# A change to a kernel

A Trainium2 kernel in raw Bass. Each change is traced through the code before it is run; then its result is given, and at the end why.

## The inputs

The reference program's inputs, by name, type and shape:

~~~text
x: float32 [4, 1024, 512]
ctx_1024: float32 [4, 1024, 512]
itok_BxS_8_8191: int32 [4, 1024]
itok_BxS2_1_8191: int32 [4, 1024]
mask_BxSxS2_if1: int32 [4, 1024, 1024]
g_xattn: float32 [1]
g_ffn: float32 [1]
L0_xattn_W_q: float32 [512, 512]
L0_xattn_W_k: float32 [512, 512]
L0_xattn_W_v: float32 [512, 512]
L0_xattn_W_o: float32 [512, 512]
L0_ffn_gamma_light: float32 [512]
L0_ffn_wq_light: float32 [512, 512]
L0_ffn_wkv_light: float32 [512, 1024]
L0_ffn_wo_light: float32 [512, 512]
L0_ffn_q_routing_token: float32 [512]
L0_ffn_kv_routing_token: float32 [512]
L0_ffn_gamma_heavy: float32 [512]
L0_ffn_wq_heavy: float32 [512, 512]
L0_ffn_wkv_heavy: float32 [1024, 512]
L0_ffn_wo_heavy: float32 [512, 512]
~~~

## The kernel

This version passes the check below. Parts that the changes do not touch are left out, as marked.

~~~python
from contextlib import ExitStack
import numpy as np
import concourse.bass as bass
from concourse import mybir
F32 = mybir.dt.float32
F16 = mybir.dt.float16
I32 = mybir.dt.int32
ALU = mybir.AluOpType
ACT = mybir.ActivationFunctionType
AX = mybir.AxisListType
P = 128
B, S, D = 4, 1024, 512
NT = S // P
KT = D // P
XH, XD = 16, D // 16
GH = P // XD
NG = XH // GH
FH, FD = 8, D // 8
HP = FH // 2
NQ = 512
# ... lines 21 to 31 left out
    def sb(self, name, shape, dt=F32):
        return self.ctx.enter_context(self.nc.sbuf_tensor(f"{self.phase}_{name}", shape, dt))
    def ps(self, name, shape, dt=F32):
        return self.ctx.enter_context(self.nc.psum_tensor(f"{self.phase}_{name}", shape, dt))
    def sem(self, name):
        return self.ctx.enter_context(self.nc.semaphore(f"{self.phase}_{name}"))
def prime(eng, *sems):
    for sem in sems:
        eng.sem_inc(sem, 1)
def after(eng, sem, count):
    eng.wait_ge(sem, count + 1)
def alone(eng, passed):
    eng.sem_inc(passed, 1)
class Chain:
    def __init__(self, eng, sem, base=0):
        self.eng, self.sem, self.base, self.n = eng, sem, base, 0
# ... lines 48 to 53 left out
def prepare_weights(nc, t, keep):
    with ExitStack() as ctx:
# ... lines 56 to 71 left out
        stored = m.sem("stored")
# ... lines 73 to 124 left out
        def _(act):
# ... lines 126 to 133 left out
            for n in range(N_TURN):
# ... lines 135 to 137 left out
                if which >= 4:
                    act.activation(dst, tp[:, n % 2].rearrange("p o c -> p (o c)"), ACT.Copy,
                                   scale=gam[:, 1, kt:kt + 1]).then_inc(copied, 1)
# ... lines 141 to 173 left out
def cross_attention(nc, t, keep, batches=B):
    with ExitStack() as ctx:
# ... lines 176 to 179 left out
        prob = m.sb("prob", [P, 3, S])
        prob_t = m.sb("prob_t", [P, 2, GH, NT, 2 * P])
        attn_t = m.sb("attn_t", [P, NG, S])
        w_qk = m.sb("w_qk", [P, 2, KT, P])
        w_v = m.sb("w_v", [P, KT, P])
        part = m.sb("part", [P, 2, S], F16)
        q_stack = m.sb("q_stack", [P, 2, GH, S], F16)
        k_stack = m.sb("k_stack", [P, 2, GH, S], F16)
        v_g = m.sb("v_g", [P, NT, P])
        neg_max = m.sb("neg_max", [P, NT * GH])
        row_sum = m.sb("row_sum", [P, NT * GH])
        den = m.sb("den", [P, 2, GH])
        inv = m.sb("inv", [P, 2, GH])
# ... lines 193 to 210 left out
        score_ps = m.ps("score_ps", [P, 2, S])
        turn_ps = m.ps("turn_ps", [P, 2, KT, P])
        attn_ps = m.ps("attn_ps", [P, 512])
        spare_ps = m.ps("spare_ps", [P, 512])
# ... lines 215 to 217 left out
        w_qk_in, w_v_in, w_o_in = m.sem("w_qk_in"), m.sem("w_v_in"), m.sem("w_o_in")
        dve_did, pool_did = m.sem("dve_did"), m.sem("pool_did")
        turned, turned_out = m.sem("turned"), m.sem("turned_out")
        qk_made, v_made = m.sem("qk_made"), m.sem("v_made")
        high_done, low_done, v_out = m.sem("high_done"), m.sem("low_done"), m.sem("v_out")
        scored, biased, exped = m.sem("scored"), m.sem("biased"), m.sem("exped")
        turn_a, turn_b, out_a, out_b = m.sem("turn_a"), m.sem("turn_b"), m.sem("out_a"), m.sem("out_b")
        den_made, inverted, widened = m.sem("den_made"), m.sem("inverted"), m.sem("widened")
        den_turned, den_out = m.sem("den_turned"), m.sem("den_out")
        attended, normed = m.sem("attended"), m.sem("normed")
        projected, x1_made = m.sem("projected"), m.sem("x1_made")
        passed = m.sem("passed")
        block = ctx.enter_context(nc.Block())
        STEPS = NT * GH
        ALL = NG * STEPS
        PER_PAIR = 2 * GH
        GP = STEPS // PER_PAIR
        PAIRS = ALL // PER_PAIR
        QK_PARTS = NG * 4
        V_PARTS = NG * 2
        LN_MARKS = 3 * NT + 1
        TO_END = LN_MARKS + 2 + 2 * NT
        TO_SQUARES = TO_END + LN_MARKS + NT + 1
        DVE_BATCH = TO_SQUARES + 2 * NT + 1 + NT
        POOL_BATCH = 3
        TURNS = 3 * NT
        WINDOWS = [("v", 0), ("v", 1), ("k", 0), ("k", 1), None, ("q", 0), ("q", 1), None]
        WINDOW_AT = (3, 6)
        ATTEND_AT = {1: (0, 3), 2: (3, 6), 5: (6, NT)}
        def window_of(n, stage):
            for w, at in enumerate(WINDOW_AT):
                first = n - stage
                if first >= 0 and first % PER_PAIR == at:
                    g, pair = divmod(first // PER_PAIR, GP)
                    kind = WINDOWS[2 * pair + w]
                    if kind and (kind[0] == "v" or g + 1 < NG):
                        return (g + (kind[0] != "v"), *kind)
            return None
        def qk_part(g, kind, c):
            return 4 * g + 2 * (kind == "q") + c
        @block.sync
        def _(sp):
            def load_qk(g):
                sp.dma_start(w_qk[:], t["xattn_wt"][g, 0:2].rearrange("i p k o -> p i k o")).then_inc(w_qk_in, 16)
            def load_v(g):
                sp.dma_start(w_v[:], t["xattn_wt"][g, 2]).then_inc(w_v_in, 16)
            def stack_up(b, g, kind, c):
                sp.wait_ge(high_done, b * QK_PARTS + qk_part(g, kind, c) + 1)
                after(sp, low_done, b * QK_PARTS + qk_part(g, kind, c) + 1)
                cols = slice(0, S) if kind == "k" else slice(c * 512, (c + 1) * 512)
                for r in range(4):
                    for j in range(GH):
                        which = r // 2 if kind == "k" else r % 2
                        stack = k_stack if kind == "k" else q_stack
                        sp.dma_start(stack[r * XD:(r + 1) * XD, g % 2, j, cols],
                                     part[j * XD:(j + 1) * XD, which, cols]
                                     ).then_inc(k_in if kind == "k" else q_in[c], 16)
            with sp.Fori(0, batches) as b:
                load_qk(0)
                load_v(0)
                sp.dma_start(cs, t["ctx_1024"][bass.ds(b, 1)].rearrange("a (t p) d -> p (a t) d", p=P)).then_inc(c_in, 16)
                sp.dma_start(xs, t["x"][bass.ds(b, 1)].rearrange("a (t p) d -> p (a t) d", p=P)).then_inc(x_in, 16)
                sp.dma_start(kpos_i, t["itok_BxS2_1_8191"][bass.ds(b, 1)].to_broadcast([P, S])).then_inc(pos_in, 16)
                sp.dma_start(pos_i[:], t["itok_BxS_8_8191"][bass.ds(b, 1)].rearrange("a (t p) -> p (a t)", p=P),
                             allow_slow_non_contiguous=True).then_inc(pos_in, 16)
                sp.dma_start(mask, t["mask_BxSxS2_if1"][bass.ds(b, 1)].rearrange("a (t p) s -> p (a t) s", p=P)
                             ).then_inc(mask_in, 16)
                stack_up(b, 0, "k", 1)
                stack_up(b, 0, "q", 0)
                stack_up(b, 0, "q", 1)
                for g in range(NG):
                    if g + 1 < NG:
                        sp.wait_ge(qk_made, b * QK_PARTS + 4 * g + 4)
                        load_qk(g + 1)
                        sp.wait_ge(v_made, b * V_PARTS + 2 * g + 2)
                        load_v(g + 1)
                        stack_up(b, g + 1, "k", 1)
                        stack_up(b, g + 1, "q", 0)
                        stack_up(b, g + 1, "q", 1)
                after(sp, attended, (b + 1) * PAIRS)
                sp.dma_start(xs, t["x"][bass.ds(b, 1)].rearrange("a (t p) d -> p (a t) d", p=P)).then_inc(x_again, 16)
                sp.dma_start(wo_t, t["xattn_wo_t"]).then_inc(w_o_in, 16)
                for i, n in enumerate(("L0_ffn_q_routing_token", "L0_ffn_kv_routing_token")):
                    sp.dma_start(tokens[:, i], t[n].rearrange("(a n) -> a n", a=1).to_broadcast([P, D])
                                 ).then_inc(w_o_in, 16)
                sp.wait_ge(dve_did, (b + 1) * DVE_BATCH)
                sp.dma_start(t["x1"][bass.ds(b, 1)].rearrange("a (t p) d -> p (a t) d", p=P), cs).then_inc(out_stored, 16)
                sp.dma_start(t["yn"][bass.ds(b, 1)].rearrange("a (t p) d -> p (a t) d", p=P), xs).then_inc(out_stored, 16)
                after(sp, turned_out, (b + 1) * TURNS)
                sp.dma_start(t["yn_t"][bass.ds(b, 1)].rearrange("a p k s -> p (a k) s"), xn_t[:]).then_inc(out_stored, 16)
                sp.wait_ge(out_stored, (b + 1) * 48)
                alone(sp, passed)
        @block.gpsimd
        def _(pool):
            prime(pool, widened)
            with pool.Fori(0, batches) as b:
                def power(slot, at):
                    pool.wait_ge(dve_did, b * DVE_BATCH + at)
# ... lines 316 to 318 left out
                for q in range(NG * NT):
                    pool.wait_ge(exped, b * ALL + (q + 1) * GH)
                    alone(pool, passed)
                    cols = q % NT * GH
                    nc.gpsimd.tensor_scalar(den[:, q % 2], row_sum[:, cols:cols + GH], 1.0, 1.0,
                                            ALU.add, ALU.mult).then_inc(den_made, 1)
                    after(pool, den_turned, b * NG * NT + max(q - 1, 0))
                    pool.wait_ge(inverted, b * NG * NT + q + 1)
                    alone(pool, passed)
                    nc.gpsimd.tensor_scalar(den_wide[:, q % 2],
                                            inv[:, q % 2].unsqueeze(2).to_broadcast([P, GH, XD]), 1.0, 1.0,
                                            ALU.mult, ALU.mult).then_inc(widened, 1)
# ... lines 331 to 333 left out
        def _(act):
            prime(act, turned_out, out_a, den_out)
            with act.Fori(0, batches) as b:
                def turn_out(first, dst):
                    for i in range(NT):
                        act.wait_ge(turned, b * TURNS + first + i + 1)
                        act.activation(dst[:, :, i * P:(i + 1) * P], turn_ps[:, i % 2], ACT.Copy).then_inc(turned_out, 1)
                def high(g, kind, c, src):
                    act.wait_ge(qk_made, b * QK_PARTS + qk_part(g, kind, c) + 1)
                    if kind == "q" and c == 0:
                        act.wait_ge(k_in, (b * NG + g + 1) * 256)
                    elif kind == "k" and c == 0:
                        if g:
                            for h in range(2):
                                act.wait_ge(q_in[h], (b * NG + g) * 256)
                        else:
                            after(act, scored, b * ALL)
                    act.activation(part[:, 0, c * 512:(c + 1) * 512], src, ACT.Copy).then_inc(high_done, 1)
                def expo(n):
                    after(act, biased, b * ALL + n + 1)
                    s = n % STEPS
                    act.activation(prob[:, n % 3], prob[:, n % 3], ACT.Exp, scale=-1.0, bias=neg_max[:, s:s + 1],
                                   accum_out=row_sum[:, s:s + 1]).then_inc(exped, 1)
                def inverse_out(pair):
                    after(act, den_turned, b * NG * NT + 2 * pair + 2)
                    after(act, normed, b * PAIRS + pair)
                    act.activation(den_t[:], spare_ps[:, 0:2 * P], ACT.Copy).then_inc(den_out, 1)
# ... lines 361 to 365 left out
                for n in range(ALL):
# ... lines 367 to 372 left out
                    half = n // GH % 2
# ... lines 374 to 388 left out
        def _(dve):
            prime(dve, normed, biased, x1_made, out_b, low_done)
            with dve.Fori(0, batches) as b:
# ... lines 392 to 405 left out
                def low(g, kind, c, src):
                    dve.wait_ge(high_done, b * QK_PARTS + qk_part(g, kind, c) + 1)
                    cols = slice(c * 512, (c + 1) * 512)
                    dve.tensor_tensor(part[:, 1, cols], src, part[:, 0, cols], ALU.subtract).then_inc(low_done, 1)
                def bias(n):
                    g, s = divmod(n, STEPS)
                    qt, j = divmod(s, GH)
# ... lines 413 to 416 left out
                    dve.tensor_tensor_reduce(out=prob[:, n % 3], in0=dist[:, qt], in1=score_ps[:, n % 2],
                                             scale=keep["slopes"][:, g * GH + j:g * GH + j + 1], scalar=3.0e38,
                                             op0=ALU.add, op1=ALU.min,
                                             accum_out=neg_max[:, s:s + 1]).then_inc(biased, 1)
                def invert(q):
                    dve.wait_ge(den_made, b * NG * NT + q + 1)
                    after(dve, widened, b * NG * NT + max(q - 1, 0))
                    dve.reciprocal(inv[:, q % 2], den[:, q % 2]).then_inc(inverted, 1)
                def norm(pair):
                    g, at = divmod(pair, GP)
                    after(dve, attended, b * PAIRS + pair + 1)
                    after(dve, den_out, b * PAIRS + pair + 1)
                    dve.tensor_tensor(attn_t[:, g, at * 2 * P:(at + 1) * 2 * P], attn_ps[:, 0:2 * P], den_t[:],
                                      ALU.mult).then_inc(normed, 1)
# ... lines 431 to 502 left out
                def project(g, kind, c, out, k):
                    w, src = (1, ctx_t) if kind == "k" else (0, xn_t)
                    ins = pe.matmul(out, w_qk[:, w, k], src[:, k, c * 512:(c + 1) * 512], start=k == 0, stop=k == KT - 1)
                    if k == KT - 1:
                        ins.then_inc(qk_made, 1)
                def fill(w, stage):
                    g, kind, c = w
                    if stage == 0:
                        if kind == "v":
                            after(pe, low_done, b * QK_PARTS + 4 * g + 4)
                            pe.wait_ge(w_v_in, (b * NG + g + 1) * 16)
                            if c:
                                pe.wait_ge(v_out, b * V_PARTS + 2 * g + 1)
                        else:
                            pe.wait_ge(v_out, b * V_PARTS + 2 * g)
                            after(pe, low_done, b * QK_PARTS + qk_part(g, kind, c))
                            pe.wait_ge(w_qk_in, (b * NG + g + 1) * 16)
                        after(pe, den_out, b * PAIRS + done_pairs[0])
                    if kind == "v":
                        for i in range(2):
                            i += 2 * stage
                            for k in range(KT):
                                ins = pe.matmul(spare_ps[:, i * P:(i + 1) * P], ctx_t[:, k, (4 * c + i) * P:(4 * c + i + 1) * P],
                                                w_v[:, k], start=k == 0, stop=k == KT - 1)
                        if stage:
                            ins.then_inc(v_made, 1)
                    else:
                        for k in range(2):
                            project(g, kind, c, spare_ps[:], 2 * stage + k)
                def score(n):
                    g, s = divmod(n, STEPS)
                    qt, j = divmod(s, GH)
                    if n >= 2:
                        after(pe, biased, b * ALL + n - 1)
                    if s == 0:
                        pe.wait_ge(k_in, (b * NG + g + 1) * 256)
                        pe.wait_ge(q_in[0], (b * NG + g + 1) * 256)
                    if s == STEPS // 2:
                        pe.wait_ge(q_in[1], (b * NG + g + 1) * 256)
                    for c in range(2):
                        ins = pe.matmul(score_ps[:, n % 2, c * 512:(c + 1) * 512], q_stack[:, g % 2, j, qt * P:(qt + 1) * P],
                                        k_stack[:, g % 2, j, c * 512:(c + 1) * 512], start=True, stop=True)
                    ins.then_inc(scored, 1)
# ... lines 546 to 551 left out
                def attend(pair, first, last):
                    if first == 0:
                        after(pe, out_a, b * ALL + (pair + 1) * PER_PAIR)
                        after(pe, out_b, b * ALL + (pair + 1) * PER_PAIR)
                        after(pe, normed, b * PAIRS + pair)
                        if pair % GP == 0:
                            pe.wait_ge(v_out, b * V_PARTS + (pair // GP) * 2 + 2)
                    for k in range(first, last):
                        for j in range(GH):
                            ins = pe.matmul(attn_ps[j * XD:(j + 1) * XD, 0:2 * P], v_g[:, k, j * XD:(j + 1) * XD],
                                            prob_t[:, pair % 2, j, k], start=k == 0, stop=k == NT - 1)
                    if last == NT:
                        ins.then_inc(attended, 1)
# ... lines 565 to 627 left out
        y_t = m.sb("y_t", [P, 2, KT, D])
# ... lines 629 to 631 left out
        prob = m.sb("prob", [P, 2, 2, HP, P])
        prob_t = m.sb("prob_t", [P, 2, 2, HP, P])
        attn_t = m.sb("attn_t", [P, 2, HP, P])
        top = m.sb("top", [P, 2, FH])
        total = m.sb("total", [P, 2, FH])
        inv = m.sb("inv", [P, 2, FH])
        score_ps = m.ps("score_ps", [P, 2, HP, P])
        turn_ps = m.ps("turn_ps", [P, 2, HP, P])
        attn_ps = m.ps("attn_ps", [P, HP, P])
        proj_ps = m.ps("proj_ps", [P, 2, D])
        w_in, stored, passed = m.sem("w_in"), m.sem("stored"), m.sem("passed")
        y_in = [m.sem(f"y_in{half}") for half in range(2)]
        x_in = [m.sem(f"x_in{half}") for half in range(2)]
        projected, proj_out = m.sem("projected"), m.sem("proj_out")
        scored, topped, shifted, exped = m.sem("scored"), m.sem("topped"), m.sem("shifted"), m.sem("exped")
        summed, inverted, scaled = m.sem("summed"), m.sem("inverted"), m.sem("scaled")
        turned, turned_out, attended, attn_out = m.sem("turned"), m.sem("turned_out"), m.sem("attended"), m.sem("attn_out")
# ... lines 649 to 787 left out
def route(nc, t, keep):
    with ExitStack() as ctx:
        m = Memory(nc, ctx, "r")
        G = 2 * B
# ... lines 792 to 802 left out
        score = m.sb("score", [P, G, NT])
# ... lines 804 to 811 left out
        rows = m.sb("rows", [P, 2, NT, D])
        sum_ps = m.ps("sum_ps", [P, 512])
        turn_ps = m.ps("turn_ps", [P, 512])
        dve_did, act_did, pe_did, pool_did = m.sem("dve_did"), m.sem("act_did"), m.sem("pe_did"), m.sem("pool_did")
        exped, summed, added, logged = m.sem("exped"), m.sem("summed"), m.sem("added"), m.sem("logged")
        step_did = m.sem("step_did")
        score_out, scores_in, rows_in, scattered = m.sem("score_out"), m.sem("scores_in"), [m.sem(f"rows_in{b}") for b in range(B)], [m.sem(f"scattered{b}") for b in range(B)]
        shifted, renewed, scored, ranked = m.sem("shifted"), m.sem("renewed"), m.sem("scored"), m.sem("ranked")
# ... lines 820 to 892 left out
        def _(act):
            with act.Fori(0, N) as i:
                act.wait_ge(step_did, i * 4 + 3)
                act.activation(e[:], x[:], ACT.Exp).then_inc(exped, 1)
# ... lines 897 to 899 left out
            act.activation(score[:], x[:], ACT.Exp).then_inc(scored, 1)
        @block.tensor
        def _(pe):
            with pe.Fori(0, N) as i:
                pe.wait_ge(summed, i + 1)
                pe.matmul(sum_ps[:, 0:G], keep["ones"][:], part_sum[:], start=True, stop=True).then_inc(added, 1)
            pe.wait_ge(scored, 1)
            pe.transpose(turn_ps[0:B * NT, 0:P], score[:, 0:B].rearrange("p b t -> p (b t)"), keep["ident"][:]
                         ).then_inc(pe_did, 1)
        @block.gpsimd
        def _(pool):
            pool.wait_ge(dve_did, 6)
            nc.gpsimd.partition_all_reduce(s_max[:], part_max[:], P, bass.bass_isa.ReduceOp.max).then_inc(pool_did, 1)
            pool.wait_ge(ranked, 1)
            for b in range(B):
                pool.wait_ge(rows_in[b], 16)
                for i in range(NT):
                    nc.gpsimd.indirect_dma_start(
                        t["q_rows"], bass.IndirectOffsetOnAxis(keep["place"][:, b, i:i + 1], 0),
                        rows[:, b % 2, i], None, bounds_check=B * NQ - 1, oob_is_err=False).then_inc(scattered[b], 16)
            for b in range(B):
                pool.wait_ge(scattered[b], 16 * NT)
        @block.sync
        def _(sp):
            for b in range(2):
                sp.dma_start(rows[:, b], t["yn"][b].rearrange("(t p) d -> p t d", p=P)).then_inc(rows_in[b], 16)
            sp.wait_ge(dve_did, 12)
            sp.dma_start(t["scores"], score_rows[:]).then_inc(score_out, 16)
            sp.wait_ge(score_out, 16)
            sp.dma_start(all_scores[:], t["scores"].unsqueeze(0).to_broadcast([P, B * NT, P])).then_inc(scores_in, 16)
            for b in range(2, B):
                sp.wait_ge(scattered[b - 2], 16 * NT)
                sp.dma_start(rows[:, b % 2], t["yn"][b].rearrange("(t p) d -> p t d", p=P)).then_inc(rows_in[b], 16)
def heavy_attention(nc, t, keep):
    with ExitStack() as ctx:
        m = Memory(nc, ctx, "h")
        QT = NQ // P
# ... lines 937 to 1002 stand in the diff
                sp.wait_ge(stored, (b + 1) * 16)
                alone(sp, passed)
        @block.gpsimd
# ... lines 1006 to 1114 stand in the diff
                    for k in range(KT):
                        ins = pe.transpose(turn_ps[:, i % 2, k], q_rows[:, i, k * P:(k + 1) * P], keep["ident"][:])
                    ins.then_inc(rows_turned, 1)
# ... lines 1118 to 1189 stand in the diff
                    for k in range(HP):
                        ins = pe.matmul(score_ps[:, i % 2, 0:D], attn_t[:, k, i * P:(i + 1) * P], w_o[:, k],
                                        start=k == 0, stop=k == HP - 1)
                    ins.then_inc(projected, 1)
def combine(nc, t, keep):
    with ExitStack() as ctx:
        m = Memory(nc, ctx, "c")
        mid = m.sb("mid", [P, B, NT, D])
        routed = m.sb("routed", [P, B, NT, D])
        mid_in = [m.sem(f"mid_in{b}") for b in range(B)]
        cleared = m.sem("cleared")
        gathered = [m.sem(f"gathered{b}") for b in range(B)]
        added, stored = m.sem("added"), m.sem("stored")
        block = ctx.enter_context(nc.Block())
        @block.sync
        def _(sp):
            for b in range(B):
                sp.dma_start(mid[:, b], t["mid"][b].rearrange("(t p) d -> p t d", p=P)).then_inc(mid_in[b], 16)
            for b in range(B):
                sp.wait_ge(added, (b + 1) * NT)
                sp.dma_start(t["out"][b].rearrange("(t p) d -> p t d", p=P), mid[:, b]).then_inc(stored, 16)
            sp.wait_ge(stored, B * 16)
        @block.gpsimd
        def _(pool):
            for b in range(B):
                pool.wait_ge(cleared, b + 1)
                for i in range(NT):
                    nc.gpsimd.indirect_dma_start(
                        routed[:, b, i], None, t["h_rows"], bass.IndirectOffsetOnAxis(keep["place"][:, b, i:i + 1], 0),
                        bounds_check=B * NQ - 1, oob_is_err=False).then_inc(gathered[b], 16)
        @block.vector
        def _(dve):
            for b in range(B):
                dve.memset(routed[:, b], 0.0).then_inc(cleared, 1)
            for b in range(B):
                dve.wait_ge(mid_in[b], 16)
                dve.wait_ge(gathered[b], 16 * NT)
                for i in range(NT):
                    dve.scalar_tensor_tensor(mid[:, b, i], routed[:, b, i], keep["q_gate"][:, b, i:i + 1], mid[:, b, i],
                                             ALU.mult, ALU.add).then_inc(added, 1)
def build(nc, t, phases=9):
    def scratch(name, shape, dt=F32):
        t[name] = nc.dram_tensor(name, shape, dt, kind="Internal").ap()
# ... lines 1233 to 1245 left out
        keep = {
            "ident": m.sb("ident", [P, P]), "ones": m.sb("ones", [P, P]),
            "before": m.sb("before", [P, P]), "after": m.sb("after", [P, P]),
            "minus_half": m.sb("minus_half", [P, NT]), "slopes": m.sb("slopes", [P, XH]),
            "gates": m.sb("gates", [P, 2]), "route_s": m.sb("route_s", [P, 2, B, NT]),
            "factor": m.sb("factor", [P, 2, B, NT]), "q_gate": m.sb("q_gate", [P, B, NT]),
# ... lines 1252 to 1281 left out
~~~

## The check

Each version is built for the chip and then run in the instruction-level simulator with its race detector on. The run must end, and the outputs must be finite and agree with the reference within bounds. A version can fail by a data race, a semaphore race, a deadlock, NaN or inf, wrong values, a read of memory that it has not written, or a refusal by the build. The simulator fills memory that was never written with NaN and refuses most reads of bytes that still belong to an earlier tile.

## Change 1, to the kernel above

~~~diff
--- before.py
+++ after.py
@@ -937,66 +937,83 @@
         y_t = m.sb("y_t", [P, KT, S])
         q_rows = m.sb("q_rows", [P, QT, D])
         xq_t = m.sb("xq_t", [P, KT, NQ])
-        wg = m.sb("wg", [P, 3, KT, P])
+        w_qk = m.sb("w_qk", [P, 2, KT, P])
+        w_v = m.sb("w_v", [P, KT, P])
         w_o = m.sb("w_o", [P, KT, D])
         part = m.sb("part", [P, 2, NQ + S], F16)
-        q_stack = m.sb("q_stack", [P, 2, NQ], F16)
-        k_stack = m.sb("k_stack", [P, 2, 2, S], F16)
+        q_stack = m.sb("q_stack", [P, 2, 2, NQ], F16)
+        k_stack = m.sb("k_stack", [P, 2, 2, 2, S], F16)
         v_g = m.sb("v_g", [P, NT, P])
         factor_b = m.sb("factor_b", [P, NT])
         prob = m.sb("prob", [P, 3, S])
-        prob_t = m.sb("prob_t", [P, 2, 2, NT, 2 * P])
+        prob_t = m.sb("prob_t", [P, 2, 2, NT, NQ])
         attn_t = m.sb("attn_t", [P, HP, NQ])
-        neg_max = m.sb("neg_max", [P, QT * 2])
-        row_sum = m.sb("row_sum", [P, QT * 2])
-        inv = m.sb("inv", [P, QT, 2])
-        inv_wide = m.sb("inv_wide", [P, 2, 2, FD])
-        inv_t = m.sb("inv_t", [P, 2 * P])
+        neg_max = m.sb("neg_max", [P, 2, QT * 2])
+        row_sum = m.sb("row_sum", [P, 2, QT * 2])
+        inv = m.sb("inv", [P, QT * 2])
+        inv_wide = m.sb("inv_wide", [P, QT * 2, FD])
+        inv_t = m.sb("inv_t", [P, NQ])
         out_rows = m.sb("out_rows", [P, QT, D])
         score_ps = m.ps("score_ps", [P, 2, S])
         turn_ps = m.ps("turn_ps", [P, 2, 4, P])
-        attn_ps = m.ps("attn_ps", [P, 512])
-        inv_ps = m.ps("inv_ps", [P, 512])
-        y_in, rows_in, w_in, wo_in, stack_in, stored = (m.sem(n) for n in
-                                                        ("y_in", "rows_in", "w_in", "wo_in", "stack_in", "stored"))
+        attn_ps = m.ps("attn_ps", [P, NQ])
+        spare_ps = m.ps("spare_ps", [P, 512])
+        y_in, rows_in, w_qk_in, w_v_in, wo_in, stored = (m.sem(n) for n in
+                                                         ("y_in", "rows_in", "w_qk_in", "w_v_in", "wo_in", "stored"))
+        stack_in = m.sem("stack_in")
         rows_turned, rows_turned_out, factor_set = m.sem("rows_turned"), m.sem("rows_turned_out"), m.sem("factor_set")
         made, v_made, high_done, low_done, v_out = (m.sem(n) for n in ("made", "v_made", "high_done", "low_done", "v_out"))
         scored, topped, exped = m.sem("scored"), m.sem("topped"), m.sem("exped")
         turn_a, turn_b, out_a, out_b = m.sem("turn_a"), m.sem("turn_b"), m.sem("out_a"), m.sem("out_b")
         inverted, widened, inv_turned, inv_out = (m.sem(n) for n in ("inverted", "widened", "inv_turned", "inv_out"))
+        attended, normed, projected, proj_out = (m.sem(n) for n in ("attended", "normed", "projected", "proj_out"))
         passed = m.sem("passed")
-        attended, normed, projected, proj_out = (m.sem(n) for n in ("attended", "normed", "projected", "proj_out"))
         block = ctx.enter_context(nc.Block())
-        STEPS, PAIRS, PER_PAIR = QT * 2, QT // 2, 4
+        STEPS = QT * 2
+        ALL = HP * STEPS
         STACK = 2 * (2 + 4) * 16
+        PARTS = 3 * HP
+        FILLS = {0: ("qk", 0), 1: ("qk", 1), 2: ("qk", 2), 3: ("inverse", 0), 5: ("v", 0), 6: ("v", 1)}
+        ATTEND_AT = {0: (0, 2), 1: (2, 4), 2: (4, 6), 3: (6, NT)}
+        def fill_of(n):
+            g, s = divmod(n, STEPS)
+            if n < 0 or s not in FILLS:
+                return None
+            kind, c = FILLS[s]
+            g += {"qk": 1, "inverse": -1, "v": 0}[kind]
+            return (kind, g, c) if 0 <= g < HP else None
         @block.sync
         def _(sp):
+            def load_qk(g):
+                sp.dma_start(w_qk[:], t["heavy_wt"][g, 0:2].rearrange("i p k o -> p i k o")).then_inc(w_qk_in, 16)
+            def load_v(g):
+                sp.dma_start(w_v[:], t["heavy_wt"][g, 2]).then_inc(w_v_in, 16)
+            def stack_up(b, g):
+                sp.wait_ge(high_done, b * PARTS + 3 * g + 3)
+                after(sp, low_done, b * PARTS + 3 * g + 3)
+                for h in range(2):
+                    rows = slice(h * FD, (h + 1) * FD)
+                    for half in range(2):
+                        sp.dma_start(q_stack[half * FD:(half + 1) * FD, g % 2, h], part[rows, half, 0:NQ]
+                                     ).then_inc(stack_in, 16)
+                        for r in range(2):
+                            sp.dma_start(k_stack[r * FD:(r + 1) * FD, g % 2, half, h], part[rows, half, NQ:]
+                                         ).then_inc(stack_in, 16)
             sp.dma_start(w_o[:], t["L0_ffn_wo_heavy"].rearrange("(k p) o -> p k o", p=P)).then_inc(wo_in, 16)
             with sp.Fori(0, B) as b:
-                after(sp, v_made, b * HP * NT)
-                alone(sp, passed)
-                after(sp, rows_turned, b * QT)
                 sp.dma_start(q_rows[:], t["q_rows"].rearrange("(b t p) d -> b p t d", b=B, p=P)[bass.ds(b, 1)]
                              .rearrange("a p t d -> p (a t) d")).then_inc(rows_in, 16)
+                load_qk(0)
                 sp.dma_start(y_t[:], t["yn_t"][bass.ds(b, 1)].rearrange("a p k s -> p (a k) s")).then_inc(y_in, 16)
-                with sp.Fori(0, HP) as g:
-                    it = b * HP + g
-                    after(sp, v_made, it * NT)
-                    alone(sp, passed)
-                    after(sp, made, it * 3)
-                    sp.dma_start(wg[:], t["heavy_wt"][bass.ds(g, 1)].rearrange("a i p k o -> p (a i) k o")
-                                 ).then_inc(w_in, 16)
-                    after(sp, scored, it * STEPS)
-                    alone(sp, passed)
-                    sp.wait_ge(low_done, it * 3 + 3)
-                    sp.wait_ge(high_done, it * 3 + 3)
-                    for h in range(2):
-                        rows = slice(h * FD, (h + 1) * FD)
-                        for half in range(2):
-                            sp.dma_start(q_stack[half * FD:(half + 1) * FD, h], part[rows, half, 0:NQ]).then_inc(stack_in, 16)
-                            for r in range(2):
-                                sp.dma_start(k_stack[r * FD:(r + 1) * FD, half, h], part[rows, half, NQ:]
-                                             ).then_inc(stack_in, 16)
+                load_v(0)
+                stack_up(b, 0)
+                for g in range(HP - 1):
+                    sp.wait_ge(made, b * PARTS + 3 * g + 3)
+                    load_qk(g + 1)
+                    sp.wait_ge(v_made, (b * HP + g + 1) * 2)
+                    load_v(g + 1)
+                    stack_up(b, g + 1)
+                sp.wait_ge(v_made, (b + 1) * HP * 2)
                 after(sp, proj_out, (b + 1) * QT)
                 sp.dma_start(t["h_rows"].rearrange("(b t p) d -> b p t d", b=B, p=P)[bass.ds(b, 1)]
                              .rearrange("a p t d -> p (a t) d"), out_rows[:]).then_inc(stored, 16)
@@ -1006,109 +1023,175 @@
         def _(pool):
             prime(pool, widened)
             with pool.Fori(0, B * HP) as it:
-                for qt in range(QT):
-                    pool.wait_ge(inverted, it * QT + qt + 1)
-                    after(pool, inv_turned, it * QT + max(qt - 1, 0))
-                    alone(pool, passed)
-                    nc.gpsimd.tensor_scalar(inv_wide[:, qt % 2], inv[:, qt].unsqueeze(2).to_broadcast([P, 2, FD]),
-                                            1.0, 1.0, ALU.mult, ALU.mult).then_inc(widened, 1)
+                pool.wait_ge(inverted, it + 1)
+                after(pool, inv_turned, it)
+                alone(pool, passed)
+                nc.gpsimd.tensor_scalar(inv_wide[:], inv[:].unsqueeze(2).to_broadcast([P, QT * 2, FD]),
+                                        1.0, 1.0, ALU.mult, ALU.mult).then_inc(widened, 1)
         @block.scalar
         def _(act):
             prime(act, exped, out_a, inv_out, proj_out)
             with act.Fori(0, B) as b:
+                def high(g, n, src):
+                    act.wait_ge(made, b * PARTS + 3 * g + n + 1)
+                    if n == 0 and g:
+                        act.wait_ge(stack_in, (b * HP + g) * STACK)
+                    elif n == 0:
+                        after(act, scored, b * ALL)
+                    act.activation(part[:, 0, n * 512:(n + 1) * 512], src, ACT.Copy).then_inc(high_done, 1)
+                def expo(n):
+                    g, s = divmod(n, STEPS)
+                    act.wait_ge(topped, b * ALL + n + 1)
+                    if n >= 3:
+                        act.wait_ge(turn_b, b * ALL + n - 2)
+                    act.activation(prob[:, n % 3], score_ps[:, n % 2], ACT.Exp, scale=-1.0, bias=neg_max[:, g % 2, s:s + 1],
+                                   accum_out=row_sum[:, g % 2, s:s + 1]).then_inc(exped, 1)
+                def inverse_out(g):
+                    after(act, inv_turned, b * HP + g + 1)
+                    after(act, normed, b * HP + g)
+                    act.activation(inv_t[:], spare_ps[:], ACT.Copy).then_inc(inv_out, 1)
                 for i in range(QT):
-                    after(act, rows_turned, b * QT + i + 1)
+                    act.wait_ge(rows_turned, b * QT + i + 1)
                     act.activation(xq_t[:, :, i * P:(i + 1) * P], turn_ps[:, i % 2], ACT.Copy).then_inc(rows_turned_out, 1)
-                with act.Fori(0, HP) as g:
-                    it = b * HP + g
-                    after(act, scored, it * STEPS)
-                    for n in range(3):
-                        after(act, made, it * 3 + n + 1)
-                        act.activation(part[:, 0, n * 512:(n + 1) * 512], score_ps[:, n // 2, n % 2 * 512:n % 2 * 512 + 512],
-                                       ACT.Copy).then_inc(high_done, 1)
-                    def expo(s):
-                        act.wait_ge(topped, it * STEPS + s + 1)
-                        if s >= 3:
-                            act.wait_ge(turn_b, it * STEPS + s - 2)
-                        act.activation(prob[:, s % 3], score_ps[:, s % 2], ACT.Exp, scale=-1.0, bias=neg_max[:, s:s + 1],
-                                       accum_out=row_sum[:, s:s + 1]).then_inc(exped, 1)
-                    def inverse_out(pair):
-                        after(act, inv_turned, it * QT + 2 * pair + 2)
-                        after(act, normed, it * PAIRS + pair)
-                        act.activation(inv_t[:], inv_ps[:, 0:2 * P], ACT.Copy).then_inc(inv_out, 1)
-                    expo(0)
-                    for s in range(STEPS):
-                        pair, at = divmod(s, PER_PAIR)
-                        if s + 1 < STEPS:
-                            expo(s + 1)
-                        if at == 0:
-                            after(act, attended, it * PAIRS)
-                        act.wait_ge(turn_a, it * STEPS + s + 1)
-                        act.activation(prob_t[:, pair % 2, s % 2, 0:4, at // 2 * P:at // 2 * P + P], turn_ps[:, 0],
-                                       ACT.Copy).then_inc(out_a, 1)
-                        if at == 2 and pair:
-                            inverse_out(pair - 1)
-                    inverse_out(PAIRS - 1)
+                for n in range(3):
+                    high(0, n, score_ps[:, n // 2, n % 2 * 512:n % 2 * 512 + 512])
+                expo(0)
+                for n in range(ALL):
+                    g, s = divmod(n, STEPS)
+                    if n + 1 < ALL:
+                        expo(n + 1)
+                    if s == 0:
+                        after(act, attended, b * HP + max(g - 1, 0))
+                    act.wait_ge(turn_a, b * ALL + n + 1)
+                    act.activation(prob_t[:, g % 2, n % 2, 0:4, s // 2 * P:s // 2 * P + P], turn_ps[:, 0],
+                                   ACT.Copy).then_inc(out_a, 1)
+                    f = fill_of(n - 1)
+                    if f and f[0] == "qk":
+                        high(f[1], f[2], spare_ps[:])
+                    elif f and f[0] == "inverse":
+                        inverse_out(f[1])
+                inverse_out(HP - 1)
                 for i in range(QT):
                     act.wait_ge(projected, b * QT + i + 1)
                     act.activation(out_rows[:, i], score_ps[:, i % 2, 0:D], ACT.Copy).then_inc(proj_out, 1)
         @block.vector
         def _(dve):
-            prime(dve, v_out, out_b, normed)
+            prime(dve, v_out, out_b, normed, low_done)
             with dve.Fori(0, B) as b:
+                def low(g, n, src):
+                    dve.wait_ge(high_done, b * PARTS + 3 * g + n + 1)
+                    cols = slice(n * 512, (n + 1) * 512)
+                    dve.tensor_tensor(part[:, 1, cols], src, part[:, 0, cols], ALU.subtract).then_inc(low_done, 1)
+                def least(n):
+                    g, s = divmod(n, STEPS)
+                    after(dve, scored, b * ALL + n + 1)
+                    dve.tensor_reduce(neg_max[:, g % 2, s:s + 1], score_ps[:, n % 2], axis=AX.X, op=ALU.min
+                                      ).then_inc(topped, 1)
+                def invert(g):
+                    after(dve, exped, b * ALL + (g + 1) * STEPS)
+                    after(dve, widened, b * HP + g)
+                    dve.reciprocal(inv[:], row_sum[:, g % 2]).then_inc(inverted, 1)
+                def norm(g):
+                    after(dve, attended, b * HP + g + 1)
+                    after(dve, inv_out, b * HP + g + 1)
+                    dve.tensor_tensor(attn_t[:, g], attn_ps[:], inv_t[:], ALU.mult).then_inc(normed, 1)
                 after(dve, v_out, b * HP * 2)
                 dve.tensor_copy(factor_b[:].unsqueeze(1), keep["factor"][:, 1, bass.ds(b, 1)]).then_inc(factor_set, 1)
+                for n in range(3):
+                    low(0, n, score_ps[:, n // 2, n % 2 * 512:n % 2 * 512 + 512])
                 dve.wait_ge(factor_set, b + 1)
-                alone(dve, passed)
-                with dve.Fori(0, HP) as g:
-                    it = b * HP + g
-                    for n in range(3):
-                        dve.wait_ge(high_done, it * 3 + n + 1)
-                        dve.tensor_tensor(part[:, 1, n * 512:(n + 1) * 512], score_ps[:, n // 2, n % 2 * 512:n % 2 * 512 + 512],
-                                          part[:, 0, n * 512:(n + 1) * 512], ALU.subtract).then_inc(low_done, 1)
-                    after(dve, attended, it * PAIRS)
-                    for c in range(2):
-                        after(dve, v_made, it * NT + 4 * c + 4)
-                        dve.tensor_tensor(v_g[:, 4 * c:4 * c + 4], turn_ps[:, c],
+                least(0)
+                least(1)
+                for n in range(ALL):
+                    g, s = divmod(n, STEPS)
+                    if n + 2 < ALL:
+                        least(n + 2)
+                    if s == 0:
+                        after(dve, attended, b * HP + max(g - 1, 0))
+                    dve.wait_ge(turn_b, b * ALL + n + 1)
+                    dve.tensor_copy(prob_t[:, g % 2, n % 2, 4:8, s // 2 * P:s // 2 * P + P], turn_ps[:, 1]
+                                    ).then_inc(out_b, 1)
+                    if s == 0 and g:
+                        invert(g - 1)
+                    f = fill_of(n - 1)
+                    if f and f[0] == "qk":
+                        low(f[1], f[2], spare_ps[:])
+                    elif f and f[0] == "inverse":
+                        norm(f[1])
+                    elif f:
+                        c = f[2]
+                        dve.wait_ge(v_made, b * HP * 2 + 2 * g + c + 1)
+                        after(dve, attended, b * HP + g)
+                        dve.tensor_tensor(v_g[:, 4 * c:4 * c + 4], spare_ps[:].rearrange("p (i o) -> p i o", o=P),
                                           factor_b[:, 4 * c:4 * c + 4].unsqueeze(2).to_broadcast([P, 4, P]),
                                           ALU.mult).then_inc(v_out, 1)
-                    def least(s):
-                        after(dve, scored, it * STEPS + s + 1)
-                        dve.tensor_reduce(neg_max[:, s:s + 1], score_ps[:, s % 2], axis=AX.X, op=ALU.min).then_inc(topped, 1)
-                    def invert(qt):
-                        after(dve, exped, it * STEPS + 2 * qt + 2)
-                        dve.reciprocal(inv[:, qt], row_sum[:, 2 * qt:2 * qt + 2]).then_inc(inverted, 1)
-                    def norm(pair):
-                        after(dve, attended, it * PAIRS + pair + 1)
-                        after(dve, inv_out, it * PAIRS + pair + 1)
-                        dve.tensor_tensor(attn_t[:, bass.ds(g, 1), pair * 2 * P:(pair + 1) * 2 * P],
-                                          attn_ps[:, 0:2 * P].unsqueeze(1), inv_t[:].unsqueeze(1),
-                                          ALU.mult).then_inc(normed, 1)
-                    after(dve, widened, it * QT)
-                    least(0)
-                    least(1)
-                    for s in range(STEPS):
-                        pair, at = divmod(s, PER_PAIR)
-                        if at == 0:
-                            after(dve, attended, it * PAIRS)
-                        dve.wait_ge(turn_b, it * STEPS + s + 1)
-                        dve.tensor_copy(prob_t[:, pair % 2, s % 2, 4:8, at // 2 * P:at // 2 * P + P], turn_ps[:, 1]
-                                        ).then_inc(out_b, 1)
-                        if s + 2 < STEPS:
-                            least(s + 2)
-                        if s and s % 2 == 0:
-                            invert(s // 2 - 1)
-                        if at == 3 and pair:
-                            norm(pair - 1)
-                    invert(QT - 1)
-                    norm(PAIRS - 1)
+                invert(HP - 1)
+                norm(HP - 1)
         @block.tensor
         def _(pe):
-            prime(pe, v_made, made, rows_turned, scored, inv_turned, attended)
+            prime(pe, scored, inv_turned, attended)
             with pe.Fori(0, B) as b:
+                def project(g, n, out):
+                    w, src = (0, xq_t[:]) if n == 0 else (1, y_t[:, :, (n - 1) * 512:n * 512])
+                    for k in range(KT):
+                        ins = pe.matmul(out, w_qk[:, w, k], src[:, k], start=k == 0, stop=k == KT - 1)
+                    ins.then_inc(made, 1)
+                def emptied(f):
+                    kind, g, c = f
+                    if kind == "qk":
+                        after(pe, low_done, b * PARTS + 3 * g + c + 1)
+                    elif kind == "v":
+                        after(pe, v_out, b * HP * 2 + 2 * g + c + 1)
+                    else:
+                        after(pe, inv_out, b * HP + g + 1)
+                def fill(f):
+                    kind, g, c = f
+                    if kind == "qk":
+                        pe.wait_ge(w_qk_in, (b * HP + g + 1) * 16)
+                        project(g, c, spare_ps[:])
+                    elif kind == "v":
+                        pe.wait_ge(w_v_in, (b * HP + g + 1) * 16)
+                        for i in range(4):
+                            for k in range(KT):
+                                ins = pe.matmul(spare_ps[:, i * P:(i + 1) * P],
+                                                y_t[:, k, (4 * c + i) * P:(4 * c + i + 1) * P], w_v[:, k],
+                                                start=k == 0, stop=k == KT - 1)
+                        ins.then_inc(v_made, 1)
+                    else:
+                        after(pe, widened, b * HP + g + 1)
+                        for q in range(QT):
+                            ins = pe.transpose(spare_ps[:, q * P:(q + 1) * P],
+                                               inv_wide[:, 2 * q:2 * q + 2].rearrange("p h d -> p (h d)"), keep["ident"][:])
+                        ins.then_inc(inv_turned, 1)
+                def score(n):
+                    g, s = divmod(n, STEPS)
+                    qt, h = divmod(s, 2)
+                    if n >= 2:
+                        after(pe, exped, b * ALL + n - 1)
+                    if s == 0:
+                        pe.wait_ge(stack_in, (b * HP + g + 1) * STACK)
+                    for c in range(2):
+                        for half in range(2):
+                            ins = pe.matmul(score_ps[:, n % 2, c * 512:(c + 1) * 512],
+                                            q_stack[:, g % 2, h, qt * P:(qt + 1) * P],
+                                            k_stack[:, g % 2, half, h, c * 512:(c + 1) * 512],
+                                            start=half == 0, stop=half == 1)
+                    ins.then_inc(scored, 1)
+                def attend(g, first, last):
+                    if first == 0:
+                        after(pe, out_a, b * ALL + (g + 1) * STEPS)
+                        after(pe, out_b, b * ALL + (g + 1) * STEPS)
+                        after(pe, normed, b * HP + g)
+                        after(pe, v_out, b * HP * 2 + 2 * g + 2)
+                    for k in range(first, last):
+                        for h in range(2):
+                            ins = pe.matmul(attn_ps[h * FD:(h + 1) * FD], v_g[:, k, h * FD:(h + 1) * FD],
+                                            prob_t[:, g % 2, h, k], start=k == 0, stop=k == NT - 1)
+                    if last == NT:
+                        ins.then_inc(attended, 1)
                 pe.wait_ge(rows_in, (b + 1) * 16)
-                after(pe, out_a, b * HP * STEPS)
-                after(pe, out_b, b * HP * STEPS)
+                after(pe, out_a, b * ALL)
+                after(pe, out_b, b * ALL)
                 for i in range(QT):
                     if i >= 2:
                         pe.wait_ge(rows_turned_out, b * QT + i - 1)
@@ -1118,72 +1201,39 @@
                 pe.wait_ge(y_in, (b + 1) * 16)
                 pe.wait_ge(rows_turned_out, (b + 1) * QT)
                 after(pe, proj_out, b * QT)
-                alone(pe, passed)
-                with pe.Fori(0, HP) as g:
-                    it = b * HP + g
-                    pe.wait_ge(w_in, (it + 1) * 16)
-                    after(pe, exped, it * STEPS)
-                    for n in range(3):
-                        w, src = (0, xq_t[:]) if n == 0 else (1, y_t[:, :, (n - 1) * 512:n * 512])
-                        for k in range(KT):
-                            ins = pe.matmul(score_ps[:, n // 2, n % 2 * 512:n % 2 * 512 + 512], wg[:, w, k], src[:, k],
-                                            start=k == 0, stop=k == KT - 1)
-                        ins.then_inc(made, 1)
-                    after(pe, out_a, it * STEPS)
-                    after(pe, out_b, it * STEPS)
-                    for i in range(NT):
-                        for k in range(KT):
-                            ins = pe.matmul(turn_ps[:, i // 4, i % 4], y_t[:, k, i * P:(i + 1) * P], wg[:, 2, k],
-                                            start=k == 0, stop=k == KT - 1)
-                        ins.then_inc(v_made, 1)
-                    pe.wait_ge(stack_in, (it + 1) * STACK)
-                    pe.wait_ge(low_done, it * 3 + 3)
-                    after(pe, v_out, it * 2 + 2)
-                    def score(s):
-                        qt, h = divmod(s, 2)
-                        if s >= 2:
-                            after(pe, exped, it * STEPS + s - 1)
-                        for c in range(2):
-                            for half in range(2):
-                                ins = pe.matmul(score_ps[:, s % 2, c * 512:(c + 1) * 512], q_stack[:, h, qt * P:(qt + 1) * P],
-                                                k_stack[:, half, h, c * 512:(c + 1) * 512], start=half == 0, stop=half == 1)
-                        ins.then_inc(scored, 1)
-                    def turn_inverse(qt):
-                        after(pe, widened, it * QT + qt + 1)
-                        after(pe, inv_out, it * PAIRS + qt // 2)
-                        pe.transpose(inv_ps[:, (qt % 2) * P:(qt % 2 + 1) * P],
-                                     inv_wide[:, qt % 2].rearrange("p h d -> p (h d)"), keep["ident"][:]
-                                     ).then_inc(inv_turned, 1)
-                    def attend(pair):
-                        after(pe, out_a, it * STEPS + (pair + 1) * PER_PAIR)
-                        after(pe, out_b, it * STEPS + (pair + 1) * PER_PAIR)
-                        after(pe, normed, it * PAIRS + pair)
-                        for k in range(NT):
-                            for h in range(2):
-                                ins = pe.matmul(attn_ps[h * FD:(h + 1) * FD, 0:2 * P], v_g[:, k, h * FD:(h + 1) * FD],
-                                                prob_t[:, pair % 2, h, k], start=k == 0, stop=k == NT - 1)
-                        ins.then_inc(attended, 1)
-                    score(0)
-                    score(1)
-                    for s in range(STEPS):
-                        after(pe, exped, it * STEPS + s + 1)
-                        for h, (sem, out) in enumerate(((turn_a, out_a), (turn_b, out_b))):
-                            after(pe, out, it * STEPS + s)
-                            for k in range(4):
-                                ins = pe.transpose(turn_ps[:, h, k], prob[:, s % 3, (4 * h + k) * P:(4 * h + k + 1) * P],
-                                                   keep["ident"][:])
-                            ins.then_inc(sem, 1)
-                        if s + 2 < STEPS:
-                            score(s + 2)
-                        if s > 2 and s % 2 == 1:
-                            turn_inverse(s // 2 - 1)
-                        if s % PER_PAIR == 0 and s:
-                            attend(s // PER_PAIR - 1)
-                    turn_inverse(QT - 1)
-                    attend(PAIRS - 1)
+                pe.wait_ge(w_qk_in, (b * HP + 1) * 16)
+                for n in range(3):
+                    project(0, n, score_ps[:, n // 2, n % 2 * 512:n % 2 * 512 + 512])
+                after(pe, low_done, b * PARTS + 3)
+                after(pe, inv_out, b * HP)
+                score(0)
+                score(1)
+                last = None
+                for n in range(ALL):
+                    g, s = divmod(n, STEPS)
+                    if n + 2 < ALL:
+                        score(n + 2)
+                    after(pe, exped, b * ALL + n + 1)
+                    for h, (sem, out) in enumerate(((turn_a, out_a), (turn_b, out_b))):
+                        after(pe, out, b * ALL + n)
+                        for k in range(4):
+                            ins = pe.transpose(turn_ps[:, h, k], prob[:, n % 3, (4 * h + k) * P:(4 * h + k + 1) * P],
+                                               keep["ident"][:])
+                        ins.then_inc(sem, 1)
+                    if g and s in ATTEND_AT:
+                        attend(g - 1, *ATTEND_AT[s])
+                    f = fill_of(n)
+                    if f:
+                        if last:
+                            emptied(last)
+                        fill(f)
+                        last = f
+                emptied(last)
+                attend(HP - 1, 0, NT)
+                fill(("inverse", HP - 1, 0))
                 pe.wait_ge(wo_in, 16)
-                after(pe, normed, (b + 1) * HP * PAIRS)
-                after(pe, exped, (b + 1) * HP * STEPS)
+                after(pe, normed, (b + 1) * HP)
+                after(pe, exped, (b + 1) * ALL)
                 for i in range(QT):
                     if i >= 2:
                         after(pe, proj_out, b * QT + i - 1)
~~~

### Trace

**Step 1. Hunks, in the diff's order.**
- Buffers: `wg` splits into `w_qk` and `w_v`. `q_stack`, `k_stack`, `neg_max` and `row_sum` gain a slot axis `g % 2`, `prob_t` widens to NQ, and `inv` and `inv_wide` cover all of QT*2. `inv_ps` becomes `spare_ps`.
- Semaphores: `w_in` becomes `w_qk_in` and `w_v_in`.
- Constants: STEPS=8, ALL=32, STACK=192, PARTS=12, plus `FILLS`, `ATTEND_AT` and `fill_of`.
- sync: the head pair loop is unrolled, with `load_qk`, `load_v` and `stack_up(b, g)`. Waits on `made`, `v_made`, `high_done` and `low_done`.
- gpsimd: one widening per g instead of four.
- scalar: `high`, `expo`, `inverse_out`, one run of n over 32 steps.
- vector: `low`, `least`, `invert`, `norm`, and `v_g` made from `spare_ps`. `low_done` is now primed.
- tensor: `made`, `v_made` and `rows_turned` are no longer primed. Projections, V and inverse turns become fills in `spare_ps`. The score pipeline crosses groups.

**Step 2. Space.** PSUM: `score_ps` takes 4 banks, `turn_ps` 2, `attn_ps` 1 and `spare_ps` 1, so 8 of 8. SBUF for this phase, in KiB: 16+8+8+4+2+8+6+4+16+4+12+64+8+2+2+8 = 172, plus small tensors. The 128×128 constants in `keep` add 2. The rest of `keep` is partly left out, but the printed part is far below about 208.

**Step 3. Does every `after` meet a primed semaphore?** `after` adds one to its count. `exped, out_a, inv_out, proj_out` are primed by act; `v_out, out_b, normed, low_done` by dve; `scored, inv_turned, attended` by pe; `widened` by pool. The unprimed `made`, `v_made`, `rows_turned`, `high_done`, `topped`, `turn_a`, `turn_b` and `inverted` are all met by plain `wait_ge`. The counts agree.

**Step 4. Count of stack transfers.** `stack_up` issues, for 2 h and 2 halves, one q copy and two k copies: 12 × 16 = 192 = STACK. This matches `(b * HP + g + 1) * STACK`.

**Step 5. Start of batch 0.** sp loads rows, `w_qk`, `y_t` and `w_v`, then `stack_up(0, 0)` waits for `high_done` 3 and `low_done` 3 (+1). PE projects into `score_ps` banks 0, 1 and 2, giving `made`=3. act runs `high(0, 0..2)` and dve runs `low(0, 0..2)`. `low` waits for `high_done`, so the two never read one bank together. The Trainium skill's PSUM page says that even two reads by different engines in one bank and quadrant collide, and this wait keeps them apart. `stack_in` reaches 192, then `score(0)` and `score(1)` run.

**Step 6. Can `part` be overwritten while the stack copies read it?** `high(1, 0)` has `act.wait_ge(stack_in, (b * HP + g) * STACK)`, i.e. 192 for b=0, g=1. All twelve copies of group 0 have then landed. `low(1, 0)` follows `high_done` 4. Closed by that wait.

**Step 7. Trips n=0 to n=5 on PE.** At n=0, `score(2)` needs exped 1, supplied by `expo(0)`. After the turns, `fill_of(0)` = ("qk", 1, 0).
sp passes `made` 3 and issues `load_qk(1)`, so `w_qk_in` reaches 32, which is what this fill waits for. `made` becomes 4.
At n=1, `emptied` waits for `low_done` 4 (+1). dve at n=1 runs `low(1, 0)` after turn_b 2, which PE gave before `emptied`. act at n=1 supplies `high_done` 4. There is no cycle.
At n=2, ("qk", 1, 2) takes `made` to 6. At n=3, `inverse` gives g=-1, hence None. At n=4 there is no fill.
At n=5, `score(7)` runs, then `emptied` of ("qk", 1, 2), then fill ("v", 0, 0). `w_v_in` 16 is present from `load_v(0)`, and `v_made` becomes 1.

**Step 8. Is V finished before the next group's stacks are demanded?** The sync queue for g=0 runs in this order:
`sp.wait_ge(made, b * PARTS + 3 * g + 3)`, `load_qk(g + 1)`, `sp.wait_ge(v_made, (b * HP + g + 1) * 2)`, `load_v(g + 1)`, `stack_up(b, g + 1)`.
With b=0 and g=0 the V wait is for 2. With `v_made`=1 from step 7, sp stands there, and `stack_up(0, 1)` has not been issued even though `high_done` and `low_done` for group 1 are available.

**Step 9. PE at n=6.** The body begins with `if n + 2 < ALL: score(n + 2)`, so `score(8)`. There divmod(8, 8) = (1, 0), so s == 0 and `pe.wait_ge(stack_in, (b * HP + g + 1) * STACK)` waits for 384. `stack_in` stands at 192. The remaining 192 come only from `stack_up(0, 1)`, behind sp's wait for `v_made` 2.

The second increment of `v_made` belongs to `FILLS[6] = ("v", 1)`. It is issued by `fill(f)` in trip n=6, after `score(n + 2)` on the same PE stream. Could it get ahead? A wait is an instruction of the PE's own stream, and the tensor engine page has matmuls staying in program order with only weight loads pulled ahead. The V matmuls of c=1 therefore cannot pass the wait.

The cycle is: PE waits for `stack_in` 384, which needs sp, which waits for `v_made` 2, which needs PE behind its wait.

**Step 10. Could another increment break it?** `v_made` is no longer in `prime(pe, scored, inv_turned, attended)`, and only kind "v" fills increment it. One arrives at n=5 and none earlier, since steps 0 to 2 are "qk". `stack_in` has no writer but `stack_up`. Nothing breaks the cycle, and no timing matters.

**Step 11. Anything met before n=6?**
- `prob[:, n % 3]`: `expo(3)` waits for turn_b 1, so slot 0 has been read, and turn_b follows turn_a on PE.
- `score_ps`: `score(n)` waits for exped n-1 (+1), and exped follows topped.
- `turn_ps`: in the loop over n, bank 0 goes to act and bank 1 to dve, and each refill there waits for `out_a` or `out_b`.
- `spare_ps`: `emptied(last)` guards each refill.
- `factor_b` is not read before the V evacuation, and `factor_set` has been waited for by then.
- Operands: PE writes only PSUM; gpsimd reads `inv` and writes `inv_wide`, both SBUF; `low` has one PSUM input.

No earlier fault shows.

**Step 12. Later places, briefly.** Reuse of slot `g % 2` by group 2 is ordered by `made` of group 2, issued after the scores of group 0. The batch-end wait on `proj_out` protects `q_rows`, and `v_made` protects `y_t` and `w_v`. These trips are never reached.

**Step 13. Weighing.** The one fault found is certain on every schedule: in batch 0, at n=6, `score(8)` stands ahead of the fill that sp needs before it stacks group 1. The forecast is a deadlock, with no output produced.

Verdict before the run: it deadlocks (chance of passing: 3 in 100).

### Result

The version deadlocked.

~~~text
DeadlockException: Deadlock detected!
simulate(): machine quiescent with 16 timeline(s) still parked — deadlock:
  Core 0: PE waits for SP, SP waits for PE.
  The program has branches, so an instruction said to be still to come may never run.
  Core 0: PE is stuck at I-9579 (Matmult, kernel.py:1175): h_stack_in (Sem198) is 192 and must be >= 384. SP I-8521 (DMACopy, kernel.py:997) adds 16 on each pass of its loop, and SP is stuck in that loop at I-8542; 47 more instructions would add to it.
  Core 0: SP is stuck at I-8542 (DMACopy, kernel.py:990): h_v_made (Sem203) is 1 and must be >= 2. PE I-9572 (Matmult, kernel.py:1156) adds 1 on each pass of its loop, an
~~~

## Trying a fix

Steps 8 to 10 found this cycle. PE's `h_stack_in` at 192 against 384 is `score(8)`; SP's `h_v_made` at 1 against 2 is the wait before `load_v(1)`. The message's end is cut. `stack_up(b, g + 1)` needs no V, so it belongs ahead of that wait.

~~~diff
--- before.py
+++ after.py
@@ -1011,7 +1011,7 @@
                     sp.wait_ge(made, b * PARTS + 3 * g + 3)
                     load_qk(g + 1)
+                    stack_up(b, g + 1)
                     sp.wait_ge(v_made, (b * HP + g + 1) * 2)
                     load_v(g + 1)
-                    stack_up(b, g + 1)
                 sp.wait_ge(v_made, (b + 1) * HP * 2)
                 after(sp, proj_out, (b + 1) * QT)
~~~

Group 1's three parts are filled at n=0 to 2, so `stack_up` can issue before `score(8)`, and the second V fill follows. `load_v(1)` still precedes the fill at n=13 that needs `w_v_in` 32. No count or space changes; slot and `part` reuse keep their waits. The remaining risk is a fault in later groups or batches, which the first run never reached; a recount of their waits shows none. Chance of passing: 88 in 100.

The patched version passed the check.

The run confirms that batch 0 gets past n=6 and that the later groups and batches, which the forecast named as its risk, hold too; the patched version was not run on a chip. The patch cures the fault: it only reorders SP's queue, and the `v_made` wait still guards `w_v`. No part of the change is given up. Moving the V entries of `FILLS` from 5 and 6 to 4 and 5 is another possible place, untested.

## Why change 1 failed

The rule comes from the code: two in-order streams deadlock when each waits for a count that only the other can raise after its own wait. Before the change, PE made the whole of a group's V before waiting for that group's stacks, and no score crossed into the next group.

A chip would hang too (not run): the Trainium skill's "Debugging Trainium Hangs" names unsatisfiable semaphore waits as a cause.

The trace in hindsight. The trace reached the real cause. Steps 8 and 9 decided it, and both hold: step 8 set out sp's order of waits, and step 9 found `score(8)` ahead of the second V fill. Step 10 rightly ruled out any other increment.

The SBUF sum in step 2 recounts to 172 KiB.

The failing run never reached the later places in step 12. The patched version ran through them and passed, which supports that step's short reading of slot reuse and the batch end. No deciding step rested on left-out lines.

To carry over. When a change reorders work or waits on in-order queues, list each queue's waits in order and check that no wait placed ahead of an instruction that another queue needs depends on work which that other queue issues only after waiting for that instruction.
